# A change to a kernel

A Trainium2 kernel in raw Bass. Each change is traced through the code before it is run; then its result is given, and at the end why.

## The inputs

From the reference program:

~~~python
kernel_name = 'mk_dlrm_tower_d1_rec_r8_1f33e9'
~~~

The reference program's inputs, by name, type and shape:

~~~text
dense_ctx: float32 [512, 16]
ids: int32 [512, 32]
tbl_0: float32 [1250, 16]
tbl_1: float32 [1250, 16]
tbl_2: float32 [1250, 16]
tbl_3: float32 [125000, 16]
tbl_4: float32 [1000, 16]
tbl_5: float32 [125000, 16]
tbl_6: float32 [1000, 16]
tbl_7: float32 [1000, 16]
tbl_8: float32 [1250, 16]
tbl_9: float32 [1000, 16]
tbl_10: float32 [1000, 16]
tbl_11: float32 [125000, 16]
tbl_12: float32 [12500, 16]
tbl_13: float32 [125000, 16]
tbl_14: float32 [1000, 16]
tbl_15: float32 [1000, 16]
tbl_16: float32 [12500, 16]
tbl_17: float32 [1250, 16]
tbl_18: float32 [1250, 16]
tbl_19: float32 [1250, 16]
tbl_20: float32 [1000, 16]
tbl_21: float32 [12500, 16]
tbl_22: float32 [12500, 16]
tbl_23: float32 [1250, 16]
tbl_24: float32 [125000, 16]
tbl_25: float32 [12500, 16]
tbl_26: float32 [125000, 16]
tbl_27: float32 [1250, 16]
tbl_28: float32 [1250, 16]
tbl_29: float32 [12500, 16]
tbl_30: float32 [1250, 16]
tbl_31: float32 [1250, 16]
W_top1: float32 [208, 512]
b_top1: float32 [512]
W_top2: float32 [512, 256]
b_top2: float32 [256]
W_top3: float32 [256, 1]
L0_rec_W0: float32 [32, 32, 64]
L0_rec_W1: float32 [32, 64, 64]
L0_rec_W2: float32 [32, 64, 64]
~~~

## The kernel

This version passes the check below. Lines that stand in the diff are not repeated here, as marked.

~~~python
from contextlib import ExitStack
import concourse.bass as bass
from concourse import mybir
F32 = mybir.dt.float32
I32 = mybir.dt.int32
ALU = mybir.AluOpType
ACT = mybir.ActivationFunctionType
AX_X = mybir.AxisListType.X
P = 128
BATCH, FIELDS, DIM, HID = 512, 32, 16, 64
CHUNK = 32
N = CHUNK * DIM
PAIR = 2 * N
PAIRS = BATCH // (2 * CHUNK)
STREAMS = 2
MREP = 4
HROWS = P // MREP
TILES = FIELDS // MREP
HHALF = HID // HROWS
L0TILES = FIELDS // 2 // MREP
QCOLS = PAIR // MREP
# ... lines 22 to 38 stand in the diff
GRING = 4
# ... lines 40 to 51 stand in the diff
        t += nt
    return units
# ... lines 54 to 103 stand in the diff
        def ps(name, shape):
            return ctx.enter_context(nc.psum_tensor(name, shape, F32))
        def sem(name):
            return ctx.enter_context(nc.semaphore(name))
        fields_dram = [nc.dram_tensor(f"fields{p}", (2 * FIELDS, PAIR), F32).ap() for p in range(PAIRS)]
        ids_sb = sb("ids_sb", [P, PAIRS * GATHERS], I32)
# ... lines 110 to 154 stand in the diff
        relayed = [[sem(f"relayed{s}_{g}") for g in range(HHALF)] for s in range(STREAMS)]
# ... lines 156 to 168 stand in the diff
            sp.dma_start(ids_sb[:, :], ids).then_inc(ids_in, 16)
            sp.dma_start(first_sb[:, :], first_row).then_inc(ids_in, 16)
# ... lines 171 to 182 stand in the diff
            def scratch(pair):
                sp.wait_ge(rows_in[pair], 16 * GATHERS)
                for c in range(2):
                    copy = fields_dram[pair][c * FIELDS:(c + 1) * FIELDS, :]
                    sp.dma_start(copy.rearrange("m (q x) -> (m q) x", q=QUART),
# ... lines 188 to 223 stand in the diff
                    if t >= IN_FLIGHT:
                        sp.wait_ge(fields_in[s][t - IN_FLIGHT], landed)
# ... lines 226 to 236 stand in the diff
                for ab in range(2):
                    sp.dma_start(stack01[layer * HID:(layer + 1) * HID, ab * half_cols:(ab + 1) * half_cols],
                                 feats[layer][ab * HID:(ab + 1) * HID, :, :].rearrange("p c j -> p (c j)")) \
                      .then_inc(stack01_in, 16)
            sp.wait_ge(sums_done, len(ORDER))
            for ab in range(2):
                sp.dma_start(stack2[0:HID, ab * half_cols:(ab + 1) * half_cols],
                             feats[2][ab * HID:(ab + 1) * HID, :, :].rearrange("p c j -> p (c j)")) \
                  .then_inc(stack2_in, 16)
        @block.gpsimd
        def _(pool):
            def gather(i):
                pair, b = divmod(i, GATHERS)
                if b == 0 and pair >= GRING:
                    for c in range(2):
                        pool.wait_ge(scratch_in[pair % STREAMS][c], 16 * ((pair - GRING) // STREAMS + 1))
                nc.gpsimd.indirect_dma_start(
                    gathered[:, pair % GRING, b, :], None, table,
# ... lines 255 to 274 stand in the diff
                                        ALU.mult).then_inc(pz_ready, 1)
            pool.wait_ge(ids_in, 32)
            nc.gpsimd.tensor_tensor(index[:, :], ids_sb[:, :], first_sb[:, :].broadcast_to([P, PAIRS * GATHERS]),
                                    ALU.add).then_inc(index_ready, 1)
# ... lines 279 to 322 stand in the diff
                dve.wait_ge(relu_done, n + 1)
# ... lines 324 to 334 stand in the diff
        def _(act):
            def put_factors(n):
# ... lines 337 to 357 stand in the diff
                act.wait_ge(relu_done, n + 1)
                for g in range(HHALF):
                    for ab in range(2):
                        row = ab * HID + g * HROWS
# ... lines 362 to 380 stand in the diff
                nc.scalar.activation(top1[:, m, :], top1_bank(m),
                                     ACT.Relu, bias=bt1_sb[:, m:m + 1]).then_inc(top1_done, 1)
            for m in range(F_TOP2 // P):
                act.wait_ge(top2_ps, m + 1)
                nc.scalar.activation(top2[:, m, :], top2_bank(m), ACT.Relu,
                                     bias=bt2_sb[:, m:m + 1]).then_inc(top2_done, 1)
            act.wait_ge(y_ps, 1)
            nc.scalar.activation(y_sb, acc[0:1, 0, :], ACT.Copy).then_inc(y_done, 1)
            act.wait_ge(y_done, 1)
            for ab in range(2):
                act.dma_start(out.rearrange("(c a j) o -> o a c j", a=2, j=CHUNK)[:, ab, :, :],
                              y_sb[:, ab * (BATCH // 2):(ab + 1) * (BATCH // 2)]
                              .rearrange("o (c j) -> o c j", j=CHUNK)).then_inc(out_done, 16)
# ... lines 394 to 441 stand in the diff
                                 start=False, stop=True).then_inc(top1_ps, 1)
            for m in range(F_TOP2 // P):
                for j in range(F_TOP1 // P):
                    if m == 0:
                        pe.wait_ge(top1_done, j + 1)
                    last = nc.tensor.matmul(top2_bank(m), wt2_sb[:, j, m * P:(m + 1) * P],
                                            top1[:, j, :], start=j == 0, stop=j == F_TOP1 // P - 1)
                last.then_inc(top2_ps, 1)
            for m in range(F_TOP2 // P):
                pe.wait_ge(top2_done, m + 1)
                last = nc.tensor.matmul(acc[0:1, 0, :], wt3_sb[:, m:m + 1], top2[:, m, :],
                                        start=m == 0, stop=m == F_TOP2 // P - 1)
            last.then_inc(y_ps, 1)
def kernel(**inputs):
    import numpy as np
    import concourse.bacc as bacc
    from concourse.bass_utils import run_bass_kernel_spmd
    tables = [inputs[f"tbl_{f}"] for f in range(FIELDS)]
    first = np.cumsum([0] + [t.shape[0] for t in tables[:-1]])
    table = np.concatenate([np.asarray(t) for t in tables], axis=0)
    ids = np.asarray(inputs["ids"]).reshape(PAIRS, QUART, GATHERS, FIELDS).transpose(3, 1, 0, 2)
    ids = np.ascontiguousarray(ids.reshape(P, PAIRS * GATHERS))
    first_row = np.ascontiguousarray(np.repeat(first.astype(np.int32), QUART)[:, None])
    w0 = np.asarray(inputs["L0_rec_W0"])
    w0a = np.zeros((FIELDS, MREP, L0TILES, HID), w0.dtype)
    w0b = np.zeros((FIELDS, MREP, L0TILES, HID), w0.dtype)
    h = np.arange(FIELDS)
    for r in range(FIELDS // 2):
        w0a[:, r % MREP, r // MREP] = w0[h, (h + r) % FIELDS]
        if r:
            w0b[:, r % MREP, r // MREP] = w0[(h + r) % FIELDS, h]
# ... lines 473 to 478 stand in the diff
    def columns(v, tiles):
# ... lines 480 to 486 stand in the diff
        "wt1": np.asarray(inputs["W_top1"]), "bt1": columns(inputs["b_top1"], F_TOP1 // P),
        "wt2": np.asarray(inputs["W_top2"]), "bt2": columns(inputs["b_top2"], F_TOP2 // P),
        "wt3": columns(inputs["W_top3"], F_TOP2 // P),
        "dense": np.ascontiguousarray(dense.reshape(DIM, BATCH)),
    }
    nc = bacc.Bacc("TRN2", target_bir_lowering=False, num_devices=1)
    arrays = {f"in_{k}": np.ascontiguousarray(v) for k, v in arrays.items()}
    args = [nc.dram_tensor(k, v.shape, mybir.dt.from_np(v.dtype), kind="ExternalInput").ap()
            for k, v in arrays.items()]
    out = nc.dram_tensor("out_y", (BATCH, 1), F32, kind="ExternalOutput").ap()
    cin_dlrm(nc, *args, out)
    r = run_bass_kernel_spmd(nc, [arrays], core_ids=[0])
    return r.results[0]["out_y"]
~~~

## The check

Each version is built for the chip and then run in the instruction-level simulator with its race detector on. The run must end, and the outputs must be finite and agree with the reference within bounds. A version can fail by a data race, a semaphore race, a deadlock, NaN or inf, wrong values, a read of memory that it has not written, or a refusal by the build. The simulator fills memory that was never written with NaN and refuses most reads of bytes that still belong to an earlier tile. The race detector takes semaphore waits and drains, with what follows from them, as order. Queue order serves between TensorE's matmuls and transposes, except in the row-tile case below; on another engine it does not order a compute instruction's write after an earlier compute instruction's read, whatever the distance. It also counts as data races, when nothing orders them, two engines on one PSUM bank and 32-partition quadrant, reads included; two matmuls from different row tiles of one tiling mode into one bank and quadrant; and two Pool instructions in which different Q7 cores both read or both write the same 16 partitions, the cores being counted from each operand's start partition. A wait on an engine's compute instruction covers its earlier compute instructions. Most reads of SBUF or PSUM bytes last written under another tensor's name are refused, padding included.

## Change 1, to the kernel above

~~~diff
--- before.py
+++ after.py
@@ -22,17 +22,21 @@
 QUART = 4
 GATHERS = 2 * CHUNK // QUART
 F_TOP1, F_TOP2 = 512, 256
-ORDER = [(0, 0), (1, 0), (0, 1), (2, 0), (1, 1), (0, 2), (2, 1), (0, 3),
-         (1, 2), (1, 3), (2, 2), (0, 4), (2, 3), (0, 5), (1, 4), (1, 5),
-         (2, 4), (0, 6), (2, 5), (0, 7), (1, 6), (1, 7), (2, 6), (2, 7)]
+ORDER = [(0, 0), (0, 1), (1, 0), (1, 1), (2, 0),
+         (0, 2), (2, 1), (0, 3), (1, 2), (1, 3), (2, 2),
+         (0, 4), (2, 3), (0, 5), (1, 4), (1, 5), (2, 4),
+         (0, 6), (2, 5), (0, 7), (1, 6), (1, 7), (2, 6), (2, 7)]
 STEPS = range(len(ORDER))
-POOL_TILES = {(1, 0): 2, (2, 0): 2, (1, 1): 2, (2, 1): 3, (1, 2): 3, (1, 3): 3, (2, 2): 3, (2, 3): 3,
-              (1, 4): 3, (1, 5): 3, (2, 4): 3, (2, 5): 4, (1, 6): 5, (1, 7): 5, (2, 6): 5, (2, 7): 4}
+FIRST, SECOND = 0, 1
+SPREAD = (2, 3)
+SECOND_BEFORE = 5
+POOL_TILES = {(1, 0): 2, (1, 1): 3, (2, 0): 2, (2, 1): 3, (1, 2): 3, (1, 3): 3, (2, 2): 3,
+              (2, 3): 3, (1, 4): 3, (1, 5): 3, (2, 4): 3, (2, 5): 4, (1, 6): 5, (1, 7): 5, (2, 6): 5, (2, 7): 4}
 FIRST_GATHERS = 2 * GATHERS
-GATHERS_IN = {(0, 1): 10, (2, 0): 6, (1, 1): 8, (2, 1): 10, (0, 3): 2, (1, 2): 9, (1, 3): 9,
-              (2, 2): 9, (2, 3): 9, (1, 4): 8, (1, 5): 8, (2, 4): 8}
+GATHERS_IN = {(1, 0): 4, (1, 1): 8, (2, 0): 10, (0, 2): 2, (2, 1): 10, (0, 3): 2, (1, 2): 9, (1, 3): 9,
+              (2, 2): 9, (0, 4): 2, (2, 3): 8, (0, 5): 2, (1, 4): 7, (1, 5): 7, (2, 4): 7}
 SPLIT = {8: (4, 4), 7: (4, 3), 6: (3, 3), 5: (3, 2), 4: (4,), 3: (3,), 2: (2,)}
-VTILES, VRING = 4, 3
+VTILES = 10
 PRING = 4
 FRING = 3
 RRING = 3
@@ -40,12 +44,11 @@
 IN_FLIGHT = 3
 def vector_units(n):
     layer, pair = ORDER[n]
+    if n == FIRST:
+        return [(0, 0, 1), (0, 1, 1), (0, 2, 2), (0, L0TILES, 1)]
     if layer == 0:
-        return [(0, 0, 2), (0, 2, 2)] if pair == 0 else [(0, 0, L0TILES)]
-    if n == 1 or n == 3:
-        units = [(0, t, 2) for t in range(0, TILES, 2)]
-    else:
-        units = [(0, 0, 4), (0, 4, 4)]
+        return [(0, 0, L0TILES)]
+    units = [(0, t, 2) for t in range(0, TILES, 2)] if n in SPREAD else [(0, 0, 4), (0, 4, 4)]
     t = 0
     for nt in SPLIT[TILES - POOL_TILES[layer, pair]] if n < len(ORDER) - 1 else (2, 2):
         units.append((1, t, nt))
@@ -54,50 +57,87 @@
 def pool_units(n):
     layer, pair = ORDER[n]
     if layer == 0:
-        return [(0, L0TILES)]
+        return [] if n == FIRST else [(0, L0TILES)]
     return [(1, t) for t in range(TILES - POOL_TILES[layer, pair], TILES)]
-def tensor_order(n):
-    v, p = len(vector_units(n)), len(pool_units(n))
-    if ORDER[n][0] == 0:
-        return [("v", u) for u in range(v)] + [("p", 0)]
-    order, done = [], 0
-    for u in range(v):
-        while done * v < (u + 1) * p and (n > 1 or u == v - 1):
-            order.append(("p", done))
-            done += 1
-        order.append(("v", u))
-    return order
-def vectors_before(n):
-    return sum(len(vector_units(k)) for k in range(n))
-def pools_before(n):
-    return sum(len(pool_units(k)) for k in range(n))
-def products_before(n):
-    return sum(len(pool_units(k)) for k in range(n) if ORDER[k][0])
-def factors_before(n):
-    return sum(HHALF if ORDER[k][0] else 1 for k in range(n))
+def vector_program():
+    program = []
+    for n in [FIRST] + list(STEPS[2:]):
+        for u in range(len(vector_units(n))):
+            if n == 2 and u == SECOND_BEFORE:
+                program += [(SECOND, m) for m in range(len(vector_units(SECOND)))]
+            program.append((n, u))
+    return program
+def tensor_program():
+    program = []
+    for n in [FIRST] + list(STEPS[2:]):
+        v, p = len(vector_units(n)), len(pool_units(n))
+        if n in SPREAD:
+            program.append((n, "spread", 0))
+        done = 0
+        for u in range(v):
+            if n == 2 and u == SECOND_BEFORE:
+                program += [(SECOND, "v", m) for m in range(len(vector_units(SECOND)))] + [(SECOND, "p", 0)]
+            if ORDER[n][0]:
+                if n in SPREAD and u == 1:
+                    program.append((n, "spread", 1))
+                while done * v < u * p:
+                    program.append((n, "p", done))
+                    done += 1
+                if u == v - 1:
+                    program += [(n, "p", m) for m in range(done, p)]
+                    done = p
+            program.append((n, "v", u))
+        program += [(n, "p", m) for m in range(done, p)]
+    return program
+VECTOR = vector_program()
+TENSOR = tensor_program()
+POOLS = [(n, u) for n in [FIRST, 2, SECOND] + list(STEPS[3:]) for u in range(len(pool_units(n)))]
+assert VECTOR == [(n, u) for n, who, u in TENSOR if who == "v"]
+assert sorted(POOLS) == sorted((n, u) for n, who, u in TENSOR if who == "p")
+POOLS_USED = [(n, u) for n, who, u in TENSOR if who == "p"]
+def vectors_to(n):
+    return max(i for i, (m, _) in enumerate(VECTOR) if m == n) + 1
+def pools_to(n):
+    return max(i for i, (m, _) in enumerate(POOLS) if m == n) + 1
+def pools_used_to(n):
+    return max(i for i, (m, _) in enumerate(POOLS_USED) if m == n) + 1
 def step_of(layer, pair):
     return ORDER.index((layer, pair))
-FACTOR_USED = []
-for _n in STEPS:
-    for _g in range(HHALF if ORDER[_n][0] else 1):
-        _last = max(u for u, unit in enumerate(vector_units(_n)) if unit[0] == _g)
-        FACTOR_USED.append(vectors_before(_n) + _last + 1)
-PRODUCT_USED = []
-for _n in STEPS:
-    if ORDER[_n][0]:
-        PRODUCT_USED += [pools_before(_n) + _u + 1 for _u in range(len(pool_units(_n)))]
+def source(n):
+    layer, pair = ORDER[n]
+    return step_of(layer - 1, pair)
+FACTORS = list(dict.fromkeys((n, vector_units(n)[u][0]) for n, u in VECTOR))
+FACTOR_USED = [max(i for i, (n, u) in enumerate(VECTOR) if (n, vector_units(n)[u][0]) == entry) + 1
+               for entry in FACTORS]
+PUT = [entry for entry in FACTORS if entry[0] not in SPREAD]
+SPREADS = [(n, g) for n, who, g in TENSOR if who == "spread"]
+COPIED = [n for n in SPREAD if pool_units(n)]
+def places():
+    at, out = 0, []
+    for i, (n, u) in enumerate(VECTOR):
+        nt = vector_units(n)[u][2]
+        if at + nt > VTILES:
+            at = 0
+        over = [j for j, (first, tiles, _) in enumerate(out) if first < at + nt and at < first + tiles]
+        out.append((at, nt, over[-1] + 1 if over else 0))
+        at += nt
+    return out
+PLACES = places()
+PLANE = [entry for entry in POOLS if ORDER[entry[0]][0]]
+PRODUCT_USED = [POOLS_USED.index(entry) + 1 for entry in PLANE]
 def sum_places():
-    places, tiles = {}, 0
-    due = []
-    for n in STEPS:
-        for u, (_, _, nt) in enumerate(vector_units(n)):
-            tiles += nt
-            while due and tiles - due[0][1] >= 6:
-                places.setdefault((n, u), []).append(due.pop(0)[0])
-        due.append((n, tiles))
+    places, tiles, due = {}, 0, []
+    for i, (n, u) in enumerate(VECTOR):
+        tiles += vector_units(n)[u][2]
+        while due and tiles - due[0][1] >= 6:
+            places.setdefault(i, []).append(due.pop(0)[0])
+        if vectors_to(n) == i + 1:
+            due.append((n, tiles))
     return places, [n for n, _ in due]
 SUMS_AFTER, SUMS_LAST = sum_places()
-def cin_dlrm(nc, table, ids, first_row, w0a, w0b, w0c, w1, w2, wt1, bt1, wt2, bt2, wt3, dense, out):
+SUMS = [n for i in range(len(VECTOR)) for n in SUMS_AFTER.get(i, [])] + SUMS_LAST
+assert SUMS == list(STEPS), SUMS
+def cin_dlrm(nc, table, ids, first_row, unit, w0a, w0b, w0c, w1, w2, wt1, bt1, wt2, bt2, wt3, dense, out):
     with ExitStack() as ctx:
         def sb(name, shape, dt=F32):
             return ctx.enter_context(nc.sbuf_tensor(name, shape, dt))
@@ -110,45 +150,47 @@
         first_sb = sb("first_sb", [P, 1], I32)
         index = sb("index", [P, PAIRS * GATHERS], I32)
         gathered = sb("gathered", [P, GRING, GATHERS, DIM])
-        own = sb("own", [P, PAIR])
-        rotated = sb("rotated", [P, L0TILES, PAIR])
-        opposite = sb("opposite", [P, 2, QCOLS])
+        own = [sb(f"own{s}", [P, PAIR]) for s in range(STREAMS)]
+        rotated = [sb(f"rotated{s}", [P, L0TILES, PAIR]) for s in range(STREAMS)]
+        opposite = [sb(f"opposite{s}", [P, 2, QCOLS]) for s in range(STREAMS)]
         fields = [sb(f"fields_sb{s}", [P, TILES, PAIR]) for s in range(STREAMS)]
         hidden = [sb(f"hidden{s}", [P, HHALF, PAIR]) for s in range(STREAMS)]
         relu_out = [sb(f"relu_out{n}", [P, N]) for n in range(RRING)]
-        vz = sb("vz", [P, VRING, VTILES, PAIR])
+        vz = sb("vz", [P, VTILES, PAIR])
         pz = sb("pz", [P, PRING, PAIR])
         oz = sb("oz", [P, QCOLS])
+        unit_sb = sb("unit_sb", [P, P])
         w0a_sb = sb("w0a_sb", [P, L0TILES * HID])
         w0b_sb = sb("w0b_sb", [P, L0TILES * HID])
         w0c_sb = sb("w0c_sb", [P, MREP, HID])
         w_sb = [sb("w0_sb", [P, L0TILES, HID]),
                 sb("w1_sb", [P, HHALF * TILES, HID]), sb("w2_sb", [P, HHALF * TILES, HID])]
         feats = [sb(f"feats{layer}", [P, PAIRS, CHUNK]) for layer in range(3)]
-        stack01 = sb("stack01", [P, BATCH])
-        stack2 = sb("stack2", [P, BATCH])
-        wt1_sb = sb("wt1_sb", [P, F_TOP1])
-        wt1d_sb = sb("wt1d_sb", [P, F_TOP1])
-        wt2_sb = sb("wt2_sb", [P, F_TOP1 // P, F_TOP2])
         wt3_sb = sb("wt3_sb", [P, F_TOP2 // P])
         bt1_sb = sb("bt1_sb", [P, F_TOP1 // P])
         bt2_sb = sb("bt2_sb", [P, F_TOP2 // P])
-        top1 = vz[:, 0, 0:2, :].rearrange("p a (m n) -> p (a m) n", n=BATCH)
-        top2 = vz[:, 1, 0, :].rearrange("p (m n) -> p m n", n=BATCH)
-        y_sb = vz[0:1, 2, 0, 0:BATCH]
+        wt1_sb = rotated[0][:, 0, 0:F_TOP1]
+        wt1d_sb = rotated[0][:, 0, F_TOP1:2 * F_TOP1]
+        wt2_sb = rotated[0][:, 1, :].rearrange("p (m n) -> p m n", n=F_TOP2)
+        stack01 = rotated[0][:, 2, 0:BATCH]
+        stack2 = rotated[0][:, 2, BATCH:2 * BATCH]
+        top1 = vz[:, 0:2, :].rearrange("p a (m n) -> p (a m) n", n=BATCH)
+        top2 = vz[:, 2, :].rearrange("p (m n) -> p m n", n=BATCH)
+        y_sb = vz[0:1, 3, 0:BATCH]
         factor = [ps(f"factor{n}", [P, PAIR]) for n in range(FRING)]
         acc = ps("acc", [P, 2, N])
         ids_in = sem("ids_in")
         index_ready = sem("index_ready")
         rows_in = [sem(f"rows_in{p}") for p in range(PAIRS)]
         scratch_in = [[sem(f"scratch_in{s}_{c}") for c in range(2)] for s in range(STREAMS)]
-        own_in = sem("own_in")
-        rotated_in = [sem(f"rotated_in{t}") for t in range(L0TILES)]
-        opposite_in = sem("opposite_in")
+        own_in = [sem(f"own_in{s}") for s in range(STREAMS)]
+        rotated_in = [[sem(f"rotated_in{s}_{t}") for t in range(L0TILES)] for s in range(STREAMS)]
+        opposite_in = [sem(f"opposite_in{s}") for s in range(STREAMS)]
         fields_in = [[sem(f"fields_in{s}_{t}") for t in range(TILES)] for s in range(STREAMS)]
         w0_in, w0_ready, w1_in, w2_in = sem("w0_in"), sem("w0_ready"), sem("w1_in"), sem("w2_in")
+        unit_in = sem("unit_in")
         top_in, stack01_in, stack2_in = sem("top_in"), sem("stack01_in"), sem("stack2_in")
-        factor_ready = sem("factor_ready")
+        factor_put, factor_spread, hidden_copied = sem("factor_put"), sem("factor_spread"), sem("hidden_copied")
         vz_ready, vz_used = sem("vz_ready"), sem("vz_used")
         pz_ready, pz_used = sem("pz_ready"), sem("pz_used")
         relu_done, sums_done = sem("relu_done"), sem("sums_done")
@@ -156,13 +198,19 @@
         top1_ps, top1_done = sem("top1_ps"), sem("top1_done")
         top2_ps, top2_done = sem("top2_ps"), sem("top2_done")
         y_ps, y_done, out_done = sem("y_ps"), sem("y_done"), sem("out_done")
+        def factor_of(n, g):
+            return factor[FACTORS.index((n, g)) % FRING]
+        def factor_free(n, g):
+            e = FACTORS.index((n, g))
+            return FACTOR_USED[e - FRING] if e >= FRING else 0
         def top1_bank(m):
             return factor[m // 2][:, (m % 2) * N:(m % 2 + 1) * N]
         def top2_bank(m):
             return factor[2][:, m * N:(m + 1) * N]
         def relay_count(n):
-            layer, pair = ORDER[n]
-            return 32 * (2 * (pair // STREAMS) + layer)
+            _, pair = ORDER[n]
+            return 32 * sum(1 for m in STEPS[1:n + 1] if m not in SPREAD and ORDER[m][0]
+                            and ORDER[m][1] % STREAMS == pair % STREAMS)
         block = ctx.enter_context(nc.Block())
         @block.sync
         def _(sp):
@@ -171,12 +219,9 @@
             sp.dma_start(w0a_sb[:, :], w0a).then_inc(w0_in, 16)
             sp.dma_start(w0b_sb[:, :], w0b).then_inc(w0_in, 16)
             sp.dma_start(w0c_sb[:, :, :], w0c).then_inc(w0_in, 16)
+            sp.dma_start(unit_sb[:, :], unit).then_inc(unit_in, 16)
             sp.dma_start(w_sb[1][:, :, :], w1).then_inc(w1_in, 16)
             sp.dma_start(w_sb[2][:, :, :], w2).then_inc(w2_in, 16)
-            sp.dma_start(wt1_sb[:, :], wt1[0:2 * HID, :]).then_inc(top_in, 16)
-            sp.dma_start(wt1d_sb[0:HID + DIM, :], wt1[2 * HID:3 * HID + DIM, :]).then_inc(top_in, 16)
-            sp.dma_start(stack2[HID:HID + DIM, :], dense).then_inc(top_in, 16)
-            sp.dma_start(wt2_sb[:, :, :], wt2.rearrange("(m p) n -> p m n", p=P)).then_inc(top_in, 16)
             sp.dma_start(wt3_sb[:, :], wt3).then_inc(top_in, 16)
             sp.dma_start(bt1_sb[:, :], bt1).then_inc(top_in, 16)
             sp.dma_start(bt2_sb[:, :], bt2).then_inc(top_in, 16)
@@ -188,36 +233,35 @@
                                  gathered[:, pair % GRING, :, :].rearrange("p b d -> p (b d)")) \
                       .then_inc(scratch_in[pair % STREAMS][c], 16)
             def layer0_operands(pair):
-                span = fields_dram[pair]
+                span, s = fields_dram[pair], pair % STREAMS
                 landed = 16 * (pair // STREAMS + 1)
-                sp.wait_ge(scratch_in[pair % STREAMS][0], landed)
-                if pair:
-                    before = step_of(0, pair - 1)
-                    sp.wait_ge(vz_ready, vectors_before(before + 1))
-                    sp.wait_ge(factor_ready, factors_before(before + 1))
-                sp.dma_start(own[:, :],
-                             span[0:FIELDS, None, :].broadcast_to([FIELDS, MREP, PAIR])).then_inc(own_in, 16)
-                sp.wait_ge(scratch_in[pair % STREAMS][1], landed)
-                sent = [own_in]
+                sp.wait_ge(scratch_in[s][0], landed)
+                if pair >= STREAMS:
+                    before = step_of(0, pair - STREAMS)
+                    sp.wait_ge(vz_ready, vectors_to(before))
+                    sp.wait_ge(factor_put, PUT.index((before, 0)) + 1)
+                    if before != FIRST:
+                        sp.wait_ge(pz_ready, pools_to(before))
+                sp.dma_start(own[s][:, :],
+                             span[0:FIELDS, None, :].broadcast_to([FIELDS, MREP, PAIR])).then_inc(own_in[s], 16)
+                both = bass.AP(span.tensor, span.offset, [[QCOLS, P], [FIELDS // 2 * PAIR, 2], [1, QCOLS]])
+                sp.dma_start(opposite[s][:, :, :], both).then_inc(opposite_in[s], 16)
+                sp.wait_ge(scratch_in[s][1], landed)
+                sent = [own_in[s], opposite_in[s]]
                 for t in range(L0TILES):
                     turn = bass.AP(span.tensor, span.offset + MREP * t * PAIR,
                                    [[PAIR, FIELDS], [PAIR, MREP], [1, PAIR]])
                     if len(sent) >= IN_FLIGHT:
-                        sp.wait_ge(sent[-IN_FLIGHT], 16 * (pair + 1))
-                    sp.dma_start(rotated[:, t, :], turn).then_inc(rotated_in[t], 16)
-                    sent.append(rotated_in[t])
-                both = bass.AP(span.tensor, span.offset, [[QCOLS, P], [FIELDS // 2 * PAIR, 2], [1, QCOLS]])
-                sp.wait_ge(sent[-IN_FLIGHT], 16 * (pair + 1))
-                if pair:
-                    sp.wait_ge(pz_ready, pools_before(step_of(0, pair - 1) + 1))
-                sp.dma_start(opposite[:, :, :], both).then_inc(opposite_in, 16)
-            def field_tiles(pair, first, end):
+                        sp.wait_ge(sent[-IN_FLIGHT], landed)
+                    sp.dma_start(rotated[s][:, t, :], turn).then_inc(rotated_in[s][t], 16)
+                    sent.append(rotated_in[s][t])
+            def field_tiles(pair, first=0, end=TILES):
                 span, s = fields_dram[pair], pair % STREAMS
                 landed = 16 * (pair // STREAMS + 1)
                 if pair >= STREAMS and first == 0:
                     before = step_of(2, pair - STREAMS)
-                    sp.wait_ge(vz_ready, vectors_before(before + 1))
-                    sp.wait_ge(pz_ready, pools_before(before + 1))
+                    sp.wait_ge(vz_ready, vectors_to(before))
+                    sp.wait_ge(pz_ready, pools_to(before))
                 for t in range(first, end):
                     each = bass.AP(span.tensor, span.offset + MREP * t * PAIR,
                                    [[0, HROWS], [PAIR, MREP], [1, PAIR]])
@@ -226,11 +270,25 @@
                     sp.dma_start(fields[s][:, t, :], each).then_inc(fields_in[s][t], 16)
             scratch(0)
             layer0_operands(0)
-            field_tiles(0, 0, TILES)
-            for pair in range(1, PAIRS):
+            field_tiles(0, 0, 3)
+            scratch(1)
+            field_tiles(0, 3, 6)
+            layer0_operands(1)
+            field_tiles(0, 6)
+            field_tiles(1)
+            for pair in range(2, PAIRS, 2):
                 scratch(pair)
                 layer0_operands(pair)
-                field_tiles(pair, 0, TILES)
+                field_tiles(pair, 0, 4)
+                scratch(pair + 1)
+                layer0_operands(pair + 1)
+                field_tiles(pair, 4)
+                field_tiles(pair + 1)
+            sp.wait_ge(vz_ready, vectors_to(step_of(0, PAIRS - 2)))
+            sp.dma_start(wt1_sb, wt1[0:2 * HID, :]).then_inc(top_in, 16)
+            sp.dma_start(wt1d_sb[0:HID + DIM, :], wt1[2 * HID:3 * HID + DIM, :]).then_inc(top_in, 16)
+            sp.dma_start(stack2[HID:HID + DIM, :], dense).then_inc(top_in, 16)
+            sp.dma_start(wt2_sb, wt2.rearrange("(m p) n -> p m n", p=P)).then_inc(top_in, 16)
             half_cols = BATCH // 2
             for layer in range(2):
                 sp.wait_ge(sums_done, step_of(layer, PAIRS - 1) + 1)
@@ -255,20 +313,22 @@
                     bass.IndirectOffsetOnAxis(ap=index[:, i:i + 1], axis=0)).then_inc(rows_in[pair], 16)
             def opposite_product(n):
                 pair = ORDER[n][1]
-                pool.wait_ge(opposite_in, 16 * (pair + 1))
-                if pair:
-                    pool.wait_ge(pz_used, pools_before(step_of(0, pair - 1) + 1))
-                nc.gpsimd.tensor_tensor(oz[:, :], opposite[:, 0, :], opposite[:, 1, :],
-                                        ALU.mult).then_inc(pz_ready, 1)
+                pool.wait_ge(opposite_in[pair % STREAMS], 16 * (pair // STREAMS + 1))
+                if pair > 1:
+                    pool.wait_ge(pz_used, pools_used_to(step_of(0, pair - 1)))
+                nc.gpsimd.tensor_tensor(oz[:, :], opposite[pair % STREAMS][:, 0, :],
+                                        opposite[pair % STREAMS][:, 1, :], ALU.mult).then_inc(pz_ready, 1)
             def product(n, u):
                 layer, pair = ORDER[n]
                 s = pair % STREAMS
                 g, t = pool_units(n)[u]
                 if layer == 1:
                     pool.wait_ge(fields_in[s][t], 16 * (pair // STREAMS + 1))
-                if u == 0:
+                if u == 0 and n in SPREAD:
+                    pool.wait_ge(hidden_copied, COPIED.index(n) + 1)
+                elif u == 0:
                     pool.wait_ge(relayed[s][g], relay_count(n))
-                at = products_before(n) + u
+                at = PLANE.index((n, u))
                 if at >= PRING:
                     pool.wait_ge(pz_used, PRODUCT_USED[at - PRING])
                 nc.gpsimd.tensor_tensor(pz[:, at % PRING, :], fields[s][:, t, :], hidden[s][:, g, :],
@@ -279,44 +339,55 @@
             pool.wait_ge(index_ready, 1)
             for i in range(FIRST_GATHERS):
                 gather(i)
-            sent = FIRST_GATHERS
-            for n in STEPS:
-                more = GATHERS_IN.get(ORDER[n], 0)
+            sent, issued = FIRST_GATHERS, 0
+            for n, u in POOLS:
+                units, more = len(pool_units(n)), GATHERS_IN.get(ORDER[n], 0)
                 if ORDER[n][0] == 0:
                     for i in range(sent, sent + more):
                         gather(i)
                     opposite_product(n)
+                    sent += more
                 else:
-                    units = len(pool_units(n))
-                    for u in range(units):
-                        product(n, u)
-                        for i in range(sent + more * u // units, sent + more * (u + 1) // units):
-                            gather(i)
-                sent += more
-            assert sent == PAIRS * GATHERS
+                    issued = issued if u else 0
+                    product(n, u)
+                    for i in range(more * u // units, more * (u + 1) // units):
+                        gather(sent)
+                        sent += 1
+            assert sent == PAIRS * GATHERS, sent
         @block.vector
         def _(dve):
             dve.wait_ge(w0_in, 48)
             nc.vector.tensor_tensor(w_sb[0][:, :, :].rearrange("p t k -> p (t k)"), w0a_sb[:, :], w0b_sb[:, :],
                                     ALU.add).then_inc(w0_ready, 1)
-            def product(n, u):
+            def product(i):
+                n, u = VECTOR[i]
                 layer, pair = ORDER[n]
                 s = pair % STREAMS
+                landed = 16 * (pair // STREAMS + 1)
                 g, t, nt = vector_units(n)[u]
-                at = vectors_before(n) + u
-                entry = factors_before(n) + g
+                at, _, free = PLACES[i]
+                if free:
+                    dve.wait_ge(vz_used, free)
+                if layer == 0 and t == L0TILES:
+                    dve.wait_ge(opposite_in[s], landed)
+                    nc.vector.tensor_tensor(vz[:, at, 0:QCOLS], opposite[s][:, 0, :], opposite[s][:, 1, :],
+                                            ALU.mult).then_inc(vz_ready, 1)
+                    return
                 if u == 0 or vector_units(n)[u - 1][0] != g:
-                    dve.wait_ge(factor_ready, entry + 1)
+                    if n in SPREAD:
+                        dve.wait_ge(factor_spread, SPREADS.index((n, g)) + 1)
+                        if g == 1 and n in COPIED:
+                            dve.wait_ge(hidden_copied, COPIED.index(n) + 1)
+                    else:
+                        dve.wait_ge(factor_put, PUT.index((n, g)) + 1)
                 for tile in range(t, t + nt):
                     if layer == 0:
-                        dve.wait_ge(rotated_in[tile], 16 * (pair + 1))
+                        dve.wait_ge(rotated_in[s][tile], landed)
                     elif layer == 1 and g == 0:
-                        dve.wait_ge(fields_in[s][tile], 16 * (pair // STREAMS + 1))
-                if at >= VRING:
-                    dve.wait_ge(vz_used, at - VRING + 1)
-                src = fields[s] if layer else rotated
-                nc.vector.tensor_tensor(vz[:, at % VRING, 0:nt, :], src[:, t:t + nt, :],
-                                        factor[entry % FRING][:, None, :].broadcast_to([P, nt, PAIR]),
+                        dve.wait_ge(fields_in[s][tile], landed)
+                src = fields[s] if layer else rotated[s]
+                nc.vector.tensor_tensor(vz[:, at:at + nt, :], src[:, t:t + nt, :],
+                                        factor_of(n, g)[:, None, :].broadcast_to([P, nt, PAIR]),
                                         ALU.mult).then_inc(vz_ready, 1)
             def dim_sums(n):
                 layer, pair = ORDER[n]
@@ -324,11 +395,10 @@
                 nc.vector.tensor_reduce(feats[layer][:, pair, :],
                                         relu_out[n % RRING][:, :].rearrange("p (b d) -> p b d", d=DIM),
                                         op=ALU.add, axis=AX_X).then_inc(sums_done, 1)
-            for n in STEPS:
-                for u in range(len(vector_units(n))):
-                    product(n, u)
-                    for done in SUMS_AFTER.get((n, u), []):
-                        dim_sums(done)
+            for i in range(len(VECTOR)):
+                product(i)
+                for done in SUMS_AFTER.get(i, []):
+                    dim_sums(done)
             for done in SUMS_LAST:
                 dim_sums(done)
         @block.scalar
@@ -337,21 +407,35 @@
                 layer, pair = ORDER[n]
                 s = pair % STREAMS
                 for g in range(HHALF if layer else 1):
-                    entry = factors_before(n) + g
-                    if entry >= FRING:
-                        act.wait_ge(vz_ready, FACTOR_USED[entry - FRING])
+                    if factor_free(n, g):
+                        act.wait_ge(vz_ready, factor_free(n, g))
                     if layer == 0:
-                        act.wait_ge(own_in, 16 * (pair + 1))
-                        src = own[:, :]
+                        act.wait_ge(own_in[s], 16 * (pair // STREAMS + 1))
+                        src = own[s][:, :]
                     else:
                         act.wait_ge(relayed[s][g], relay_count(n))
                         src = hidden[s][:, g, :]
-                    nc.scalar.activation(factor[entry % FRING][:, :], src, ACT.Copy).then_inc(factor_ready, 1)
+                    nc.scalar.activation(factor_of(n, g)[:, :], src, ACT.Copy).then_inc(factor_put, 1)
+            def copy_hidden(n):
+                if n in COPIED:
+                    act.wait_ge(factor_spread, SPREADS.index((n, 1)) + 1)
+                    nc.scalar.activation(hidden[ORDER[n][1] % STREAMS][:, 1, :], factor_of(n, 1)[:, :],
+                                         ACT.Copy).then_inc(hidden_copied, 1)
             def relu(n):
-                act.wait_ge(vz_used, vectors_before(n + 1))
-                act.wait_ge(pz_used, pools_before(n + 1))
+                act.wait_ge(vz_used, vectors_to(n))
+                if pool_units(n):
+                    act.wait_ge(pz_used, pools_used_to(n))
                 if n >= RRING:
-                    act.wait_ge(sums_done, n - RRING + 1)
+                    before = n - RRING
+                    act.wait_ge(sums_done, before + 1)
+                    if ORDER[before][0] < 2:
+                        layer, pair = ORDER[before]
+                        after = step_of(layer + 1, pair)
+                        if after in SPREAD:
+                            act.wait_ge(factor_spread, SPREADS.index((after, 1)) + 1)
+                        else:
+                            for g in range(HHALF):
+                                act.wait_ge(relayed[pair % STREAMS][g], relay_count(after))
                 nc.scalar.activation(relu_out[n % RRING][:, :], acc[:, n % 2, :], ACT.Relu).then_inc(relu_done, 1)
             def relay(n):
                 s = ORDER[n][1] % STREAMS
@@ -362,19 +446,23 @@
                         act.dma_start(hidden[s][:, g, ab * N:(ab + 1) * N],
                                       relu_out[n % RRING][row:row + HROWS, None, :]
                                       .broadcast_to([HROWS, MREP, N])).then_inc(relayed[s][g], 16)
-            def source(n):
-                layer, pair = ORDER[n]
-                return step_of(layer - 1, pair) if layer else -1
-            put_factors(0)
-            for n in STEPS:
-                after = n + 1 if n + 1 < len(ORDER) else None
-                if after is not None and source(after) < n:
-                    put_factors(after)
+            put_factors(FIRST)
+            relu(FIRST)
+            copy_hidden(2)
+            put_factors(SECOND)
+            relu(SECOND)
+            relu(2)
+            relay(2)
+            copy_hidden(3)
+            put_factors(4)
+            relu(3)
+            relay(3)
+            for n in STEPS[4:]:
+                if n + 1 < len(ORDER):
+                    put_factors(n + 1)
                 relu(n)
                 if ORDER[n][0] < 2:
                     relay(n)
-                if after is not None and source(after) == n:
-                    put_factors(after)
             act.wait_ge(top_in, 112)
             for m in range(F_TOP1 // P):
                 act.wait_ge(top1_ps, m + 1)
@@ -394,48 +482,59 @@
             act.wait_ge(out_done, 32)
         @block.tensor
         def _(pe):
-            def contract(n):
+            def spread(n, g):
+                pe.wait_ge(relu_done, source(n) + 1)
+                if factor_free(n, g):
+                    pe.wait_ge(vz_ready, factor_free(n, g))
+                for ab in range(2):
+                    row = ab * HID + g * HROWS
+                    last = nc.tensor.matmul(factor_of(n, g)[:, ab * N:(ab + 1) * N], unit_sb[row:row + HROWS, :],
+                                            relu_out[source(n) % RRING][row:row + HROWS, :],
+                                            start=True, stop=True)
+                last.then_inc(factor_spread, 1)
+            def contract(n, who, u, start, stop):
                 layer, pair = ORDER[n]
-                if n >= 2:
+                if start and n >= 2:
                     pe.wait_ge(relu_done, n - 1)
-                order = tensor_order(n)
-                for at, (who, u) in enumerate(order):
-                    if who == "v":
-                        g, t, nt = vector_units(n)[u]
-                        unit = vectors_before(n) + u
-                        pe.wait_ge(vz_ready, unit + 1)
-                        pieces = [(g * TILES + t + j, vz[:, unit % VRING, j, :]) for j in range(nt)]
-                    else:
-                        g, t = pool_units(n)[u]
-                        pe.wait_ge(pz_ready, pools_before(n) + u + 1)
-                        if layer:
-                            pieces = [(g * TILES + t, pz[:, (products_before(n) + u) % PRING, :])]
-                        else:
-                            pieces = []
-                            for q in (0, 2, 1, 3):
-                                ab, cols = q // 2, slice(q % 2 * QCOLS, (q % 2 + 1) * QCOLS)
-                                last = nc.tensor.matmul(acc[ab * HID:(ab + 1) * HID, n % 2, cols],
-                                                        w0c_sb[:, q, :], oz[:, :],
-                                                        start=False, stop=q % 2 == 1)
-                    for j, (kt, z) in enumerate(pieces):
-                        start = at == 0 and j == 0
-                        stop = at == len(order) - 1 and j == len(pieces) - 1
-                        for ab in range(2):
-                            last = nc.tensor.matmul(acc[ab * HID:(ab + 1) * HID, n % 2, :],
-                                                    w_sb[layer][:, kt, :], z[:, ab * N:(ab + 1) * N],
-                                                    start=start, stop=stop)
-                    last.then_inc(vz_used if who == "v" else pz_used, 1)
+                if who == "v":
+                    g, t, nt = vector_units(n)[u]
+                    i = VECTOR.index((n, u))
+                    pe.wait_ge(vz_ready, i + 1)
+                    at = PLACES[i][0]
+                    pieces = [(g * TILES + t + j, vz[:, at + j, :]) for j in range(nt)]
+                    quarters = vz[:, at, 0:QCOLS]
+                else:
+                    g, t = pool_units(n)[u]
+                    pe.wait_ge(pz_ready, POOLS.index((n, u)) + 1)
+                    pieces = [(g * TILES + t, pz[:, PLANE.index((n, u)) % PRING, :])] if layer else []
+                    quarters = oz[:, :]
+                if layer == 0 and t == L0TILES:
+                    pieces = []
+                    for q in (0, 2, 1, 3):
+                        ab, cols = q // 2, slice(q % 2 * QCOLS, (q % 2 + 1) * QCOLS)
+                        last = nc.tensor.matmul(acc[ab * HID:(ab + 1) * HID, n % 2, cols], w0c_sb[:, q, :],
+                                                quarters, start=False, stop=q % 2 == 1)
+                for j, (kt, z) in enumerate(pieces):
+                    for ab in range(2):
+                        last = nc.tensor.matmul(acc[ab * HID:(ab + 1) * HID, n % 2, :],
+                                                w_sb[layer][:, kt, :], z[:, ab * N:(ab + 1) * N],
+                                                start=start and j == 0, stop=stop and j == len(pieces) - 1)
+                last.then_inc(vz_used if who == "v" else pz_used, 1)
             pe.wait_ge(w0_ready, 1)
-            contract(0)
             pe.wait_ge(w1_in, 16)
             pe.wait_ge(w2_in, 16)
-            for n in STEPS[1:]:
-                contract(n)
+            pe.wait_ge(unit_in, 16)
+            for at, (n, who, u) in enumerate(TENSOR):
+                if who == "spread":
+                    spread(n, u)
+                else:
+                    mine = [k for k, item in enumerate(TENSOR) if item[0] == n and item[1] != "spread"]
+                    contract(n, who, u, at == mine[0], at == mine[-1])
             pe.wait_ge(top_in, 112)
             pe.wait_ge(stack01_in, 64)
-            pe.wait_ge(vz_ready, vectors_before(len(ORDER)))
+            pe.wait_ge(vz_ready, len(VECTOR))
             for m in range(F_TOP1 // P):
-                nc.tensor.matmul(top1_bank(m), wt1_sb[:, m * P:(m + 1) * P], stack01[:, :], start=True, stop=False)
+                nc.tensor.matmul(top1_bank(m), wt1_sb[:, m * P:(m + 1) * P], stack01, start=True, stop=False)
             pe.wait_ge(stack2_in, 32)
             for m in range(F_TOP1 // P):
                 nc.tensor.matmul(top1_bank(m), wt1d_sb[0:HID + DIM, m * P:(m + 1) * P], stack2[0:HID + DIM, :],
@@ -473,6 +572,8 @@
     w0c = np.zeros((FIELDS, MREP, MREP, HID), w0.dtype)
     for i in range(MREP):
         w0c[:, i, i] = w0[h, (h + FIELDS // 2) % FIELDS]
+    unit = np.zeros((HHALF * 2, HROWS, HROWS, MREP), np.float32)
+    unit[:, np.arange(HROWS), np.arange(HROWS)] = 1
     def upper(w):
         w = np.asarray(w).reshape(TILES, MREP, HHALF, HROWS, HID).transpose(3, 1, 2, 0, 4)
         return np.ascontiguousarray(w.reshape(P, HHALF * TILES, HID))
@@ -480,7 +581,7 @@
         return np.ascontiguousarray(np.asarray(v).reshape(tiles, P).T)
     dense = np.asarray(inputs["dense_ctx"]).reshape(PAIRS, 2, CHUNK, DIM).transpose(3, 1, 0, 2)
     arrays = {
-        "table": table, "ids": ids, "first_row": first_row,
+        "table": table, "ids": ids, "first_row": first_row, "unit": unit.reshape(P, P),
         "w0a": w0a.reshape(P, -1), "w0b": w0b.reshape(P, -1),
         "w0c": w0c.reshape(P, MREP, HID),
         "w1": upper(inputs["L0_rec_W1"]), "w2": upper(inputs["L0_rec_W2"]),
~~~

### Trace

1. The diff, in order.
- ORDER is reordered, and POOL_TILES and GATHERS_IN are changed. VTILES becomes 10 with no VRING. FIRST, SECOND and SPREAD are added.
- `vector_units` and `pool_units`: step 0 gets a fourth vector unit (the opposite product) and no Pool unit.
- `vector_program`, `tensor_program`, POOLS, FACTORS, PUT, SPREADS, COPIED, PLACES and PLANE replace the counting helpers.
- SBUF: `own`, `rotated` and `opposite` are doubled. `unit_sb` is new. The top weights and stacks become views of `rotated[0]`.
- Semaphores: `own_in`, `rotated_in` and `opposite_in` per stream; `unit_in`, `factor_put`, `factor_spread` and `hidden_copied` are new.
- SP: `layer0_operands` is rewritten, with the opposite load moved forward. `field_tiles` is split and the top loads are deferred.
- Pool: loop over POOLS. DVE: loop over VECTOR, with PLACES. ACT: `copy_hidden`, new relu waits, new order. PE: `spread`, a per-unit `contract`. Host: the `unit` matrix.

2. Space is close, so it is added up in bytes per partition. ids 512, first 4, index 512, gathered 4096, own 8192, rotated 32768, opposite 4096, fields 65536, hidden 16384, relu_out 6144, vz 40960, pz 16384, oz 1024, unit 512, w0a/w0b/w0c/w0 4096, w1/w2 8192, feats 3072, wt3/bt1/bt2 32. The total is 212516 against about 212,800. Padding the four small tensors to 32 adds 92, giving 212608, which fits. PSUM: 3 × 2 factor banks + 2 = 8 banks.

3. Do the tables agree? VECTOR is 0–3 for step 0, 4–8 for (2,0..4), 9 for (1,0), 10 for (2,5), 11–16 for step 3, 17–20 for step 4. FACTORS begins (0,0),(2,0),(2,1),(1,0),(3,0),(3,1),(4,0),(4,1), with uses 4, 8, 11, 10, 15, 17, 19, 21. Tiles run 5 after step 0, 20 after step 1, 23 after step 2. Sum 0 falls at i=6 (11−5), sum 1 at i=12 (27−20), sum 2 at i=13 (29−23), so that part of the SUMS assert holds. GATHERS_IN adds up to 4+8+10+2+10+2+9+9+9+2+8+2+7+7+7 = 96, and 32+96 = 128.

4. `spread`: does the unit matrix give the relay layout? `unit[:, k, k, :] = 1` reshaped puts ones at row 32·block+k, columns 4k..4k+3. Output partition 4k+m gets relu row k, as the relay broadcast does. Row tiles: (n,0) uses rows 0 and 64, (n,1) rows 32 and 96, with `ab` going to separate banks. F1 always sees rows 0/64 and F2 rows 32/96, so no bank gets two row tiles. Starts at 0/32/64/96 are legal tile positions.

5. Can DVE read F2 while ACT's `copy_hidden` reads it? `if g == 1 and n in COPIED: dve.wait_ge(hidden_copied, ...)` puts DVE after ACT. PE's spread(3,1) waits `vz_ready` >= 11, which lies after unit 8 and hence after that copy.

6. ACT start-up: relu(0) needs `vz_used` 4; copy_hidden(2) needs spreads 1–2, which need relu_done 1. put(1) needs vz_ready 4. relu(1) needs vz_used 10 and pz_used 3; PE issues (2,v0..4), (1,v0), (1,p0) before (2,v5). relu(2) needs 11. copy_hidden(3) needs spread 4, which needs relu_done 2 and vz_ready 11. put(4) needs vz_ready 15; DVE's sum 2 at i=13 needs relu_done 3, already issued. No cycle.

7. `relu_out` reuse: relu(3) waits factor_spread 2, relu(4) waits 4, relu(5) waits `relayed[0][g]` >= 32. Overwriting `hidden[0]` in relay(2) follows relu(2), which waits pz_used 2, so the Pool reads are over.

8. SP, `layer0_operands`. The new order is `sp.wait_ge(scratch_in[s][0], landed)`, the `own` load, then `both = bass.AP(span.tensor, span.offset, [[QCOLS, P], [FIELDS // 2 * PAIR, 2], [1, QCOLS]])` with its DMA to `opposite[s]`, and only then `sp.wait_ge(scratch_in[s][1], landed)`. Before the change the opposite load stood after the second wait. Does `both` stay inside copy 0?
 - QCOLS = 256, PAIR = 1024. Block 0 covers 127·256 + 255 = 32767, so rows 0–31.
 - Block 1 adds 16·1024 = 16384, so elements 16384–49151, which are rows 16–47.
 - `scratch` writes `fields_dram[pair][c * FIELDS:(c + 1) * FIELDS, :]`, so copy 1 is rows 32–63, signalled by `scratch_in[s][1]`.
 Partitions 64–127 of block 1 read rows 32–47, which belong to copy 1.

9. Could something else order that read after copy 1? For pair 0, `scratch(0)` and `layer0_operands(0)` are adjacent. SP waited `rows_in[0]` and `scratch_in[0][0]` only. Both scratch copies are issued from SP, copy 1 after copy 0. The Trainium skill's DMA page says that two DMAs on the same queue are not ordered in completion and that a reader of what an earlier DMA wrote must wait on that DMA's semaphore. Copy 0's semaphore says nothing about copy 1. For pair 1, `field_tiles(0,3,6)` stands between, with waits only on `fields_in[0][...]`. Pool's waits on scratch_in begin at pair 4 and are not on SP. The read of rows 32–47 is unordered against their write in every pair, and the wait two lines later comes too late.

10. Is the data used? The vector unit (0, L0TILES, 1) multiplies both opposite blocks, and `w0c[:, i, i] = w0[h, (h + 16) % 32]` gives partitions of h ≥ 16 real weights. On a chip, a late copy 1 would give stale data in rows 32–47 of `fields_dram`. What a chip would read depends on timing; the missing order does not.

11. Remaining places. SP waits for steps 5, 7, 11: gathers issued are 56 ≥ 48 at step 5, 68 ≥ 64 at step 7, 95 ≥ 80 before step 11. The top loads into `rotated[0]` wait for `vectors_to(step_of(0, 6))`, the last reader of stream 0, and are views of one tensor name. top_in still totals 7·16 = 112. `own` reads only `span[0:FIELDS]`, copy 0, so its single wait is enough.

12. Weighing: the schedules, ring counts and PSUM sharing close. The opposite load reads DRAM rows 32–47 after waiting only for the copy that wrote rows 0–31. It is met at pair 0, on every schedule as a missing order. NaN from unlanded rows is the second possibility. The forecast is a data race on `fields_dram0`.

Verdict before the run: it fails with a data race (chance of passing: 4 in 100).

### Result

The version failed with a data race.

~~~text
RaceCondition: Single-core race (core 0)
READ(fields0) without proper synchronization with prior op WRITE(fields0) that updates scratch_in0_1 to 16, but this READ only waited on scratch_in0_1 >= 0. Both are SDMA packets (numbered per (queue, engine) ring, over the whole run, in the order their producers registered them): prior is packets on HWDGE queue of SP (qSPDynamicHW) engines 0,1,2,3,4,5,6,7,8,9,10,11,12,13,14,15 (#12 on engine 0); current is packets on HWDGE queue of SP (qSPDynamicHW) engines 0,1,2,3,4,5,6,7,8,9,10,11,12,13,14,15 (#14 on engine 0): the two DMAs spray these bytes over their engines differently (or the simulator  [cut]
Prior Instruction I-65 :  SP DMACopy out=[dt.float32@fields0_set+32768:[[256, 128], [1, 256]]] in=[dt.float32@gathered_set:[[1024, 128], [1, 256]]] queue=qSPDynamicHW mode=Copy oob_is_err=True cce_op=AluOpType.bypass single_packet=False ant_dge_precooked=True  update:S[scratch_in0_1]+=16
Current Instruction I-68 :  SP DMACopy out=[dt.float32@opposite0_set:[[512, 128], [256, 2], [1, 256]]] in=[dt.float32@fields0_set:[[256, 128], [16384, 2], [1, 256]]] queue=qSPDynamicHW mode=Copy oob_is_err=True cce_op=AluOpType.bypass single_packet=False ant_dge_precooked=True  update:S[opposite_in0]+=16
~~~

## Trying a fix

Steps 8 and 9 found it: I-65 is copy 1 (`+32768`, `scratch_in0_1`), I-68 the `both` load, which waited for 0 of it. The message's ring detail is cut. The existing wait must precede that load; the rotated and field loads already follow it.

~~~diff
--- before.py
+++ after.py
@@ -245,7 +245,7 @@
                 sp.dma_start(own[s][:, :],
                              span[0:FIELDS, None, :].broadcast_to([FIELDS, MREP, PAIR])).then_inc(own_in[s], 16)
+                sp.wait_ge(scratch_in[s][1], landed)
                 both = bass.AP(span.tensor, span.offset, [[QCOLS, P], [FIELDS // 2 * PAIR, 2], [1, QCOLS]])
                 sp.dma_start(opposite[s][:, :, :], both).then_inc(opposite_in[s], 16)
-                sp.wait_ge(scratch_in[s][1], landed)
                 sent = [own_in[s], opposite_in[s]]
                 for t in range(L0TILES):
~~~

The swap puts both scratch waits before the opposite load for every pair and stream, with `own` still first. No count, buffer or in-flight order changes, and copy 1 was issued earlier by SP, so the wait cannot close a cycle. The remaining risk is a second fault hidden behind this early stop, in the `spread` order or ring reuse; the waits recounted there hold, so passing is likely. Chance of passing: 87 in 100.

The patched version passed the check.

The run confirms that the order was all that was missing; it was not made on a chip. The patch cures the fault: the `both` load now starts after copy 1 has landed, and it still precedes the rotated loads, as the change intended. It gives up the overlap of the opposite load with copy 1, although block 0 and the lower half of block 1 lie in copy 0.

## Why change 1 failed

The deciding rule is in the Trainium skill's DMA page: one queue does not order a read after an earlier write, so the reader must wait for the writer's full semaphore count. Before the change the opposite load stood after that wait.

A chip would be exposed too: by the same page, rows 32–47 could be read stale and would enter the layer 0 products through `w0c_sb`. Actual damage on a chip is not run.

The trace in hindsight. The forecast before the first run was right. Step 8 decided it by working out the last element that the opposite pattern reaches, and step 9 by showing that no other wait orders SP behind copy 1. The same gap in later pairs follows from the code but was not reported. The patched version differs only in the place of one wait, so for the simulator it settles the doubts about space, the SUMS assert, deadlock, the row tiles of `spread`, `relu_out` reuse and the top weights placed in `rotated[0]`. Step 10's stale data was left as dependent on timing, and no run shows it.

To carry over. When a DMA load is moved ahead of a wait, work out the whole range its access pattern reaches and check that, for every DMA that wrote part of that range, a wait before the load covers its full completion count, directly or through another wait that follows from it. Being issued later on the same queue does not order the read.
